# A change to a kernel

A Trainium2 kernel in Tile. Each change is traced through the code before it is run; then its result is given, and at the end why.

## The inputs

From the reference program:

~~~python
kernel_name = 'mk_conv_attn_hybrid_d2_conv_nhwc384_2615e8'
~~~

The reference program's inputs, by name, type and shape:

~~~text
x: float32 [4, 32, 32, 384]
L0_conv_w_q: float32 [384, 384]
L0_conv_b_q: float32 [384]
L0_conv_w_off0: float32 [3, 3, 64, 384]
L0_conv_b_off0: float32 [384]
L0_conv_ln_g: float32 [384]
L0_conv_ln_b: float32 [384]
L0_conv_w_offp: float32 [64, 2]
L0_conv_w_k: float32 [384, 384]
L0_conv_b_k: float32 [384]
L0_conv_w_v: float32 [384, 384]
L0_conv_b_v: float32 [384]
L0_conv_w_out: float32 [384, 384]
L0_conv_b_out: float32 [384]
L0_conv_rpe: float32 [63, 63, 6]
L1_attn_qkv_w: float32 [384, 1152]
L1_attn_qkv_b: float32 [1152]
L1_attn_proj_w: float32 [384, 384]
L1_attn_proj_b: float32 [384]
L1_attn_lambda_k1: float32 [12, 32]
L1_attn_lambda_v1: float32 [12, 32]
L1_attn_lambda_k2: float32 [12, 32]
L1_attn_lambda_v2: float32 [12, 32]
L1_ffn_gate_w: float32 [384, 4]
L1_ffn_gate_b: float32 [4]
L1_ffn_w1: float32 [4, 384, 1536]
L1_ffn_b1: float32 [4, 1536]
L1_ffn_w2: float32 [4, 1536, 384]
L1_ffn_b2: float32 [4, 384]
~~~

## The kernel

This version passes the check below. Parts that the changes do not touch are left out, as marked.

~~~python
import math
from contextlib import ExitStack
import numpy as np
import concourse.bass as bass
import concourse.tile as tile
from concourse import mybir
from concourse.masks import make_identity
from concourse._compat import with_exitstack
F32 = mybir.dt.float32
I32 = mybir.dt.int32
AF = mybir.ActivationFunctionType
ALU = mybir.AluOpType
AX = mybir.AxisListType
PSUM = bass.MemoryType.PSUM
DRAM = bass.MemoryType.DRAM
P = 128
B, HI, WI, NC = 4, 32, 32, 384
N = HI * WI
NB = N // P
CK = NC // P
G, GC = 6, 64
WP = WI + 2
NPIX = (HI + 1) * WP
R_IN = 25
U_LO = 46
U_N = 96
F_N = 64
WIN = 33
WROWS = 33
H1, D1 = 12, 32
E_N, HID = 4, 1536
HC = HID // P
CAP = N * B + 512
ROWS = E_N * CAP + 2048
PHASES = [(0, 512, 1), (1, 512, 4), (2, 512, 4), (3, 512, 4), (3, 256, 9)]
N_BLK = sum(p[2] for p in PHASES)
def bc(ap, axis, n):
    dims = [list(d) for d in ap.ap]
    dims.insert(axis, [0, n])
    return bass.AP(ap.tensor, ap.offset, dims)
# ... lines 41 to 49 left out
):
    nc = tc.nc
    ctx.enter_context(nc.allow_non_contiguous_dma(reason="images and small vectors"))
    dram = ctx.enter_context(tc.tile_pool(name="dram", bufs=1, space=DRAM))
    const = ctx.enter_context(tc.tile_pool(name="const", bufs=1))
# ... lines 55 to 57 left out
    ident = const.tile([P, P], F32, tag="ident", name="ident")
    make_identity(nc, ident)
    ones = const.tile([P, P], F32, tag="ones", name="ones")
    nc.vector.memset(ones, 1.0)
    BK, BV, BQ, BO = CK, 2 * CK, 3 * CK, 4 * CK
    B1 = BO + G
    NROW = B1 + E_N * HC
    cols = const.tile([P, NROW], F32, tag="cols", name="cols")
    ab_ctx = ExitStack()
    ab = ab_ctx.enter_context(tc.tile_pool(name="ab", bufs=1, side="right"))
    bw = [ab.tile([P, NB, G, 4], F32, tag=f"bw{b}", name=f"bw{b}") for b in range(B)]
    widx = [ab.tile([P, NB, G], I32, tag=f"widx{b}", name=f"widx{b}") for b in range(B)]
    q_d = [dram.tile([CK, P, N], F32, tag=f"q_d{b}", name=f"q_d{b}") for b in range(B)]
    k_d = [dram.tile([CK, P, N], F32, tag=f"k_d{b}", name=f"k_d{b}") for b in range(B)]
    v_d = [dram.tile([N, NC], F32, tag=f"v_d{b}", name=f"v_d{b}") for b in range(B)]
    img = [dram.tile([G * NPIX, 2 * GC], F32, tag=f"img{b}", name=f"img{b}") for b in range(B)]
    x1_d = [dram.tile([N, NC], F32, tag=f"x1_d{b}", name=f"x1_d{b}") for b in range(B)]
    table = dram.tile([G * F_N * U_N, WIN], F32, tag="table", name="table")
    tn_d = dram.tile([B * N, NC], F32, tag="tn_d", name="tn_d")
    tab_d = dram.tile([ROWS, 4], F32, tag="tab_d", name="tab_d")
    b1_d = dram.tile([E_N, P, HC], F32, tag="b1_d", name="b1_d")
    def row_bcast(dst, src):
        nc.scalar.dma_start(dst, bc(src, 0, P))
    def rstd_of(pool, var, eps, shape, name):
        a = pool.tile(shape, F32, tag="rs_a", name=f"{name}_a")
        nc.vector.tensor_scalar(a, var, eps, None, ALU.add)
        r = pool.tile(shape, F32, tag="rs_r", name=f"{name}_r")
        nc.scalar.activation(r, a, AF.Sqrt)
        nc.vector.reciprocal(r, r)
        t = pool.tile(shape, F32, tag="rs_t", name=f"{name}_t")
        nc.vector.tensor_tensor(t, r, r, ALU.mult)
        nc.vector.tensor_tensor(t, t, a, ALU.mult)
        nc.vector.tensor_scalar(t, t, -0.5, 1.5, ALU.mult, ALU.add)
        nc.vector.tensor_tensor(r, r, t, ALU.mult)
        return r
    with tc.tile_pool(name="a_w", bufs=1) as aw, tc.tile_pool(name="a_1", bufs=1) as a1, tc.tile_pool(
        name="a_2", bufs=2
    ) as a2, tc.tile_pool(name="a_s", bufs=2) as asm, tc.tile_pool(
        name="a_mm", bufs=4, space=PSUM
    ) as pmm, tc.tile_pool(name="a_tr", bufs=2, space=PSUM) as ptr, tc.tile_pool(
        name="a_st", bufs=2, space=PSUM
    ) as pst:
        xin = []
        for b in range(B):
            t = a2.tile([P, NB, NC], F32, tag="xin", name=f"x{b}")
            nc.sync.dma_start(t, xs_in[b].rearrange("(k p) c -> p k c", p=P))
            xin.append(t)
        rows = aw.tile([NROW, P], F32, tag="rows", name="rows")
        for at, src, n in (
            (0, b_q, CK),
            (BK, b_k, CK),
            (BV, b_v, CK),
            (BQ, qkv_b[0:NC], CK),
        ):
# ... lines 112 to 117 left out
        pt = ptr.tile([P, 512], F32, tag="tr", name="pt_rows")
# ... lines 119 to 121 left out
        wq = aw.tile([P, CK, NC], F32, tag="wq", name="wq")
        nc.sync.dma_start(wq, w_q.rearrange("(a p) d -> p a d", p=P))
        wc = aw.tile([P, 9, CK, GC], F32, tag="wc", name="wc")
# ... lines 125 to 128 left out
        wk = aw.tile([P, CK, NC], F32, tag="wk", name="wk")
        nc.sync.dma_start(wk, w_k.rearrange("(a p) d -> p a d", p=P))
        wv = aw.tile([P, CK, NC], F32, tag="wv", name="wv")
        nc.sync.dma_start(wv, w_v.rearrange("(a p) d -> p a d", p=P))
        lng = aw.tile([P, NC], F32, tag="lng", name="lng")
        row_bcast(lng, ln_g)
        lnb = aw.tile([P, NC], F32, tag="lnb", name="lnb")
        row_bcast(lnb, ln_b)
        wp = aw.tile([P, GC, 2], F32, tag="wp", name="wp")
        row_bcast(wp.rearrange("p c t -> p (c t)"), w_offp.rearrange("c t -> (c t)"))
        ref = aw.tile([P, NB, 2], F32, tag="ref", name="ref")
        nc.scalar.dma_start(ref, c_ref)
        base = aw.tile([P, 2, G], F32, tag="base", name="base")
        nc.scalar.dma_start(base, c_base)
        up = aw.tile([R_IN, U_N], F32, tag="up", name="up")
        nc.gpsimd.dma_start(up, c_up)
        r_sb = aw.tile([R_IN, R_IN, G], F32, tag="r_sb", name="r_sb")
        nc.gpsimd.dma_start(r_sb, rpe[0:R_IN, 0:R_IN, :])
        pu = pmm.tile([P, 512], F32, tag="mm", name="pu")
# ... lines 148 to 150 left out
        u1 = aw.tile([U_N, G, R_IN], F32, tag="u1", name="u1")
# ... lines 152 to 154 left out
        uh = aw.tile([U_N, G, R_IN], F32, tag="uh", name="uh")
        nc.vector.tensor_scalar(uh, u1, 0.5, None, ALU.mult)
        u2 = aw.tile([U_N, G // 2, U_N, 2], F32, tag="u2", name="u2")
# ... lines 158 to 168 left out
        for g in range(G // 2):
            sh = aw.tile([P, U_N, WIN], F32, tag="sh", name=f"sh{g}")
            uf = u2[:, g].rearrange("u v h -> u (v h)")
            for j0 in range(0, WIN, 5):
                n = min(5, WIN - j0)
                pt = ptr.tile([P, 512], F32, tag="tr", name=f"pt_sh{g}_{j0}")
# ... lines 175 to 188 left out
        zero = aw.tile([G, GC], F32, tag="zero", name="zero")
        nc.gpsimd.memset(zero, 0.0)
        def image(b):
            return img[b].rearrange("(g y x) (e c) -> g y x e c", g=G, y=HI + 1, e=2)
# ... lines 193 to 200 left out
        def transposed(dst, src, name):
            for c in range(CK):
                pt = ptr.tile([P, 512], F32, tag="tr", name=f"pt_{name}_{c}")
                for k in range(4):
                    nc.tensor.transpose(
                        pt[:, k * P : (k + 1) * P], src[:, k, c * P : (c + 1) * P], ident
                    )
                nc.scalar.copy(dst[:, c, :], pt)
        def front(b):
            xt = xin[b]
            inv = 1.0 / (N * (NC // 32))
            def group_mean(src, name):
                ps = pst.tile([P, 512], F32, tag="st", name=f"ps_{name}")
                for k in range(NB):
                    r0 = 32 * (k % 4)
                    nc.tensor.matmul(
                        ps[r0 : r0 + 32, :NC], ones[:, :32], src(k), start=(k < 4), stop=(k >= 4)
                    )
                m = asm.tile([P, 32], F32, tag="gm", name=name)
# ... lines 220 to 222 left out
                ps = pst.tile([P, 512], F32, tag="st", name=f"ps2_{name}")
                nc.tensor.matmul(ps[:, :32], ones, m, start=True, stop=True)
                nc.vector.tensor_scalar(m, ps[:, :32], inv / 32.0, None, ALU.mult)
                return m
            def by_group(t):
                return t.rearrange("p k (g c) -> p k g c", c=12)
            def of_group(m):
                return bc(bc(m[:, :], 1, NB), 3, 12)
            m = group_mean(lambda k: xt[:, k, :], f"gmean{b}")
            yield
            xn = a1.tile([P, NB, NC], F32, tag="xn", name=f"xn{b}")
            nc.vector.tensor_tensor(by_group(xn), by_group(xt), of_group(m), ALU.subtract)
            sq = []
            for f in range(2):
                t = a2.tile([P, NB // 2, NC], F32, tag="half", bufs=1, name=f"sq{b}_{f}")
                nc.scalar.activation(t, xn[:, 4 * f : 4 * f + 4, :], AF.Square)
                sq.append(t)
            yield
            va = group_mean(lambda k: sq[k // 4][:, k % 4, :], f"gvar{b}")
            r = rstd_of(asm, va, 1e-5, [P, 32], f"grstd{b}")
            nc.vector.tensor_tensor(by_group(xn), by_group(xn), of_group(r), ALU.mult)
            yield
            xnT = a1.tile([P, CK, N], F32, tag="T", name=f"xnT{b}")
            for k0 in range(0, NB, 4):
                transposed(xnT[:, :, k0 * P : (k0 + 4) * P], xn[:, k0 : k0 + 4, :], f"xn{b}_{k0}")
            yield
            qpad = a1.tile([P, CK, WP, WP], F32, tag="qpad", name=f"qpad{b}")
            nc.gpsimd.memset(qpad, 0.0)
            for c in range(CK):
                for f in range(2):
                    ps = pmm.tile([P, 512], F32, tag="mm", name=f"psq{b}_{c}_{f}")
# ... lines 254 to 267 left out
                    qt = a2.tile([P, 512], F32, tag="kt", name=f"qt{b}_{c}_{f}")
                    nc.scalar.activation(qt, ps, AF.Identity, bias=cols[:, c : c + 1])
                    nc.sync.dma_start(q_d[b][c][:, f * 512 : (f + 1) * 512], qt)
                yield
            iv = image(b).rearrange("g y x e c -> y x e g c")
            for k in range(NB):
                for r4 in range(4):
                    for e in range(2):
                        nc.sync.dma_start(
                            iv[1 + 4 * k + r4 - e, 1 : WP - 1, e, :, :],
                            xn[32 * r4 : 32 * r4 + 32, k, :].rearrange("p (g c) -> p g c", c=GC),
                        )
            yield
            o = a1.tile([P, NB, NC], F32, tag="o", name=f"o{b}")
            oh = o.rearrange("p (f j) c -> p j f c", f=2)
            for c in range(CK):
                ps = [pmm.tile([P, 512], F32, tag="mm", name=f"pso{b}_{c}_{s}") for s in range(2)]
                for t in range(9):
                    dy, dx = divmod(t, 3)
                    for s in range(2):
                        half = slice(s * GC, (s + 1) * GC)
                        for f in range(2):
                            nc.tensor.matmul(
                                ps[s][f * GC : (f + 1) * GC, :],
                                wc[half, t, c, :],
                                qpad[half, c, 16 * f + dy : 16 * f + dy + 16, dx : dx + WI],
                                start=(t == 0),
                                stop=(t == 8),
                            )
                yield
                for s in range(2):
                    at = BO + 2 * c + s
                    oT = a2.tile([P, 512], F32, tag="oT", name=f"oT{b}_{c}_{s}")
                    nc.scalar.activation(oT, ps[s], AF.Identity, bias=cols[:, at : at + 1])
                    pt = ptr.tile([P, 512], F32, tag="tr", name=f"pt_o{b}_{c}_{s}")
                    for j in range(4):
                        nc.tensor.transpose(
                            pt[:, j * P : (j + 1) * P], oT[:, j * P : (j + 1) * P], ident
                        )
                    c0 = c * P + s * GC
                    nc.scalar.copy(
                        oh[:, :, :, c0 : c0 + GC], pt.rearrange("p (j f c) -> p j f c", j=4, f=2)
                    )
                yield
            mv = asm.tile([P, NB, 2], F32, tag="mv", name=f"omv{b}")
            for k in range(NB):
                st = asm.tile([P, 6], F32, tag="bn", name=f"obn{b}_{k}")
# ... lines 315 to 317 left out
        def tail(b):
            o, mv = normed[b]
            r = rstd_of(asm, mv[:, :, 1], 0.001, [P, NB], f"orstd{b}")
            mr = asm.tile([P, NB], F32, tag="mr", name=f"omr{b}")
# ... lines 322 to 328 left out
            nc.scalar.activation(o, o, AF.Gelu)
            yield
            off = asm.tile([P, NB, G, 2], F32, tag="off", name=f"off{b}")
            for t in range(2):
                for f in range(2):
                    blocks = slice(4 * f, 4 * f + 4)
                    pr = a2.tile([P, NB // 2, NC], F32, tag="half", bufs=1, name=f"pr{b}_{t}_{f}")
                    nc.vector.tensor_tensor(
# ... lines 337 to 343 left out
                    )
            yield
            nc.scalar.activation(off, off, AF.Tanh)
            pos = asm.tile([P, NB, G, 2], F32, tag="pos", name=f"pos{b}")
            nc.vector.tensor_scalar(pos, off, HI / 2.0, None, ALU.mult)
            nc.vector.tensor_tensor(pos, pos, bc(ref[:, :, :], 2, G), ALU.add)
            def floor(dst, src, name):
                i = asm.tile([P, NB, G, 2], I32, tag="fl_i", name=f"{name}_i")
                nc.vector.tensor_copy(i, src)
                nc.vector.tensor_copy(dst, i)
                gt = asm.tile([P, NB, G, 2], F32, tag="fl_g", name=f"{name}_g")
                nc.vector.tensor_tensor(gt, dst, src, ALU.is_gt)
                nc.vector.tensor_tensor(dst, dst, gt, ALU.subtract)
            w = asm.tile([P, NB, G, 2], F32, tag="w", name=f"w{b}")
            nc.vector.tensor_scalar(w, pos, 0.5, None, ALU.add)
            fl = asm.tile([P, NB, G, 2], F32, tag="fl", name=f"fl{b}")
# ... lines 360 to 363 left out
            w1_ = asm.tile([P, NB, G, 2], F32, tag="w1", name=f"w1{b}")
            nc.vector.tensor_scalar(w1_, w, -1.0, 1.0, ALU.mult, ALU.add)
            w4 = asm.tile([P, NB, G, 2, 2], F32, tag="w4", name=f"w4{b}")
            for s_ in range(2):
                for e in range(2):
                    nc.vector.tensor_tensor(
                        w4[:, :, :, s_, e], (w if s_ else w1_)[:, :, :, 0], (w if e else w1_)[:, :, :, 1],
                        ALU.mult,
                    )
            ad = asm.tile([P, NB, G], F32, tag="ad", name=f"ad{b}")
# ... lines 374 to 377 left out
            pidx = asm.tile([P, NB, G], I32, tag="pidx", name=f"pidx{b}")
            nc.vector.tensor_copy(pidx, ad)
            s = asm.tile([P, NB, G, 2], F32, tag="s", name=f"s{b}")
            nc.vector.tensor_scalar(s, pos, -1.0, 1.0, ALU.mult, ALU.add)
            nc.vector.tensor_scalar(s, s, float(-U_LO), float(F_N - 1 - U_LO), ALU.max, ALU.min)
            fs = asm.tile([P, NB, G, 2], F32, tag="fs", name=f"fs{b}")
# ... lines 384 to 394 left out
            for f in range(2):
                xs = a2.tile([P, NB // 2, NC], F32, tag="xs", name=f"xs{b}_{f}")
                for k4 in range(4):
                    k = 4 * f + k4
                    ga = a2.tile([P, G, 2, 2 * GC], F32, tag="ga", name=f"ga{b}_{k}")
                    for g in range(G):
                        nc.gpsimd.indirect_dma_start(
                            out=ga[:, g].rearrange("p s c -> p (s c)"),
                            out_offset=None,
# ... lines 404 to 412 left out
                    d = a2.tile([P, G, 2 * GC], F32, tag="d", name=f"d{b}_{k}")
                    nc.vector.tensor_tensor(d, ga[:, :, 0, :], ga[:, :, 1, :], ALU.add)
                    xk = xs[:, k4, :].rearrange("p (g c) -> p g c", c=GC)
                    nc.vector.tensor_tensor(xk, d[:, :, :GC], d[:, :, GC:], ALU.add)
                    yield
                xsT = a2.tile([P, CK, 512], F32, tag="xsT", name=f"xsT{b}_{f}")
                transposed(xsT, xs, f"xs{b}_{f}")
                for c in range(CK):
                    ps = pmm.tile([P, 512], F32, tag="mm", name=f"psk{b}_{c}_{f}")
# ... lines 422 to 429 left out
                    kt = a2.tile([P, 512], F32, tag="kt", name=f"kt{b}_{c}_{f}")
                    nc.scalar.activation(
                        kt, ps, AF.Identity, scale=GC**-0.5, bias=cols[:, BK + c : BK + c + 1]
                    )
                    nc.sync.dma_start(k_d[b][c][:, f * 512 : (f + 1) * 512], kt)
                for k4 in range(4):
                    k = 4 * f + k4
                    ps = pmm.tile([P, 512], F32, tag="mm", name=f"psv{b}_{k}")
# ... lines 438 to 445 left out
                    vt = a2.tile([P, NC], F32, tag="vt", name=f"vt{b}_{k}")
                    nc.scalar.copy(vt, ps[:, :NC])
                    nc.sync.dma_start(v_d[b][k * P : (k + 1) * P, :], vt)
                yield
        normed = {}
        for b in range(B + 1):
            ahead = front(b) if b < B else iter(())
            behind = tail(b - 1) if b > 0 else iter(())
            left = True
            while left:
                left = False
                for part in (ahead, ahead, behind):
                    left = next(part, part) is not part or left
    with tc.tile_pool(name="b_w", bufs=1) as bwp, tc.tile_pool(name="b_qkv", bufs=2) as bq, tc.tile_pool(
        name="b_win", bufs=4
    ) as bwin, tc.tile_pool(name="b_t", bufs=3) as bt, tc.tile_pool(name="b_o", bufs=3) as bo_, tc.tile_pool(
        name="b_s", bufs=6
    ) as bS, tc.tile_pool(name="b_m", bufs=2) as bm, tc.tile_pool(name="b_ao", bufs=1) as bao, tc.tile_pool(
        name="b_y", bufs=3
    ) as by, tc.tile_pool(name="b_ps", bufs=1, space=PSUM) as bps:
        wo = bwp.tile([P, CK, NC], F32, tag="wo", name="wo")
        nc.scalar.dma_start(wo, w_out.rearrange("(a p) d -> p a d", p=P))
        bo = bwp.tile([P, NC], F32, tag="bo", name="bo")
        row_bcast(bo, b_out)
        va = []
        for par in range(2):
            t = bwp.tile([P, NB, P], F32, tag=f"va{par}", name=f"va{par}")
            r0 = (1 - par) * GC
            nc.gpsimd.memset(t[:, :, r0 : r0 + GC], 1.0)
            va.append(t)
        table_ap = table[:, :]
        blank = bwp.tile([P, ROWS // P, 4], F32, tag="blank", name="blank")
        nc.gpsimd.memset(blank, 0.0)
        nc.gpsimd.memset(blank[:, :, 1], float(2 * B * N))
        nc.sync.dma_start(tab_d.rearrange("(p k) c -> p k c", p=P), blank)
        nc.sync.dma_start(
            b1_d.rearrange("e p a -> p e a"), cols[:, B1:NROW].rearrange("p (e a) -> p e a", e=E_N)
        )
        units = [(b, h) for b in range(B) for h in range(G)]
        ao = {}
        heads = {}
        ready = {}
        def load_v(u):
            b, h = u
            r0 = (h % 2) * GC
            nc.sync.dma_start(
                va[h % 2][:, :, r0 : r0 + GC],
                v_d[b][:, h * GC : (h + 1) * GC].rearrange("(k p) c -> p k c", p=P),
            )
        def lerp(u):
            b, h = u
            c, r0 = h // 2, (h % 2) * GC
            q = bq.tile([P, N], F32, tag="q", name=f"q{b}_{h}")
            k = bq.tile([P, NB // 2, P], F32, tag="k", name=f"k{b}_{h}")
            ks = k_d[b][c][r0 : r0 + GC, :].rearrange("p (a e j) -> p a e j", e=2, j=P)
            for e in range(2):
                half = slice(e * GC, (e + 1) * GC)
                nc.sync.dma_start(q[half, :], q_d[b][c][r0 : r0 + GC, :])
                nc.sync.dma_start(k[half], ks[:, :, e, :])
            S = []
            m = None
            for kp in range(NB // 2):
                ts, os_ = [], []
                for e in range(2):
                    nb = 2 * kp + e
                    win = bwin.tile([P, WROWS * WIN], F32, tag="win", name=f"win{b}_{h}_{nb}")
                    nc.gpsimd.indirect_dma_start(
                        out=win,
                        out_offset=None,
# ... lines 515 to 518 left out
                    t = bt.tile([P, HI, WIN], F32, tag="t", name=f"t{b}_{h}_{nb}")
# ... lines 520 to 522 left out
                    o = bo_.tile([P, HI, WI], F32, tag="o", name=f"o{b}_{h}_{nb}")
                    nc.scalar.activation(o, t[:, :, 0:WI], AF.Copy, scale=wt[2])
                    ts.append(t)
                    os_.append(o.rearrange("p y x -> p (y x)"))
                ps = [
                    bps.tile([P, N], F32, tag=f"s{e}", name=f"ps{b}_{h}_{2 * kp + e}") for e in range(2)
                ]
                for f in range(2):
                    cols_ = slice(f * 512, (f + 1) * 512)
                    for e in range(2):
                        half = slice(e * GC, (e + 1) * GC)
                        nc.tensor.matmul(
                            ps[e][:, cols_], k[half, kp, :], q[half, cols_], start=True, stop=False
                        )
                for e in range(2):
                    for f in range(2):
                        cols_ = slice(f * 512, (f + 1) * 512)
                        nc.tensor.matmul(ps[e][:, cols_], ident, os_[e][:, cols_], start=False, stop=True)
                st = bS.tile([P, 2, N], F32, tag="S", name=f"S{b}_{h}_{kp}")
                for e in range(2):
                    nc.vector.scalar_tensor_tensor(
                        st[:, e, :].rearrange("p (y x) -> p y x", x=WI),
                        ts[e][:, :, 1:WIN],
                        bw[b][:, 2 * kp + e, h, 3:4],
                        ps[e].rearrange("p (y x) -> p y x", x=WI),
                        ALU.mult,
                        ALU.add,
                    )
                S.append(st)
                if kp == 1:
                    m = bm.tile([P, 2, N], F32, tag="m", name=f"m{b}_{h}")
                    nc.vector.tensor_tensor(m, S[0], S[1], ALU.max)
                elif kp > 1:
                    nc.vector.tensor_tensor(m, m, S[kp], ALU.max)
                if kp == NB // 2 - 1:
                    nc.vector.tensor_tensor(m[:, 0, :], m[:, 0, :], m[:, 1, :], ALU.max)
                    ready[u] = S, m
                yield
        def spread(ps, col):
            for j in range(NB):
                a = col[:, j : j + 1]
                nc.tensor.matmul(
                    ps[:, j * P : (j + 1) * P],
                    bass.AP(a.tensor, a.offset, [list(a.ap[0]), [0, P]]),
                    ident,
                    start=True,
                    stop=True,
                )
        def highest(u):
            b, h = u
            m = ready[u][1]
            pm = bps.tile([P, NB, P], F32, tag="x", name=f"pm{b}_{h}")
            for j in range(NB):
                nc.tensor.transpose(pm[:, j, :], m[:, 0, j * P : (j + 1) * P], ident)
            nm = bm.tile([P, NB], F32, tag="nm", name=f"nm{b}_{h}")
            nc.vector.tensor_reduce(nm, pm, AX.X, ALU.max, negate=True)
            return nm
        later = []
        def one_later():
            if later:
                later.pop(0)()
        def soft(u, nm):
            b, h = u
            S, _ = ready.pop(u)
            pb = bps.tile([P, N], F32, tag="x", name=f"pb{b}_{h}")
            spread(pb, nm)
            pbs = bm.tile([P, N], F32, tag="pbs", bufs=1, name=f"pbs{b}_{h}")
            nc.scalar.copy(pbs, pb)
            yield
            po = [bps.tile([P, 512], F32, tag=f"o{f}", name=f"po{b}_{h}_{f}") for f in range(2)]
            for kp in range(NB // 2):
                nc.vector.tensor_tensor(S[kp], S[kp], bc((pbs if kp else pb)[:, :], 1, 2), ALU.add)
                nc.scalar.activation(S[kp], S[kp], AF.Exp)
                for e in range(2):
                    for f in range(2):
                        nc.tensor.matmul(
                            po[f],
                            va[h % 2][:, 2 * kp + e, :],
                            S[kp][:, e, f * 512 : (f + 1) * 512],
                            start=(kp == 0 and e == 0),
                            stop=(kp == NB // 2 - 1 and e == 1),
                        )
                if kp == NB // 2 - 1:
                    av = by.tile([P, N], F32, tag="av", bufs=2, name=f"av{b}_{h}")
                    for f in range(2):
                        nc.scalar.copy(av[:, f * 512 : (f + 1) * 512], po[f])
                    outputs(u, av)
                yield
        def outputs(u, av):
            b, h = u
            r0 = (h % 2) * GC
            def scaled():
                pr = bps.tile([P, NB, P], F32, tag="x", name=f"pr{b}_{h}")
                for j in range(NB):
                    nc.tensor.transpose(pr[:, j, :], av[:, j * P : (j + 1) * P], ident)
                ri = bm.tile([P, NB], F32, tag="ri", name=f"ri{b}_{h}")
                nc.vector.reciprocal(ri, pr[:, :, GC - r0])
                if h % 2 == 0:
                    heads[b] = bao.tile([P, NB, P], F32, tag="at", name=f"at{b}_{h}")
                nc.vector.tensor_tensor(
                    heads[b][:, :, r0 : r0 + GC], pr[:, :, r0 : r0 + GC], bc(ri[:, :], 2, GC), ALU.mult
                )
            def turned():
                if h == 1:
                    ao[b] = bao.tile([P, CK, N], F32, tag="ao", name=f"ao{b}")
                at = heads[b]
                pi = bps.tile([P, N], F32, tag="x", name=f"pi{b}_{h}")
                for j in range(NB):
                    nc.tensor.transpose(pi[:, j * P : (j + 1) * P], at[:, j, :], ident)
                at_ = BV + h // 2
                nc.scalar.activation(
                    ao[b][:, h // 2, :], pi, AF.Identity, bias=cols[:, at_ : at_ + 1]
                )
            def projected(j):
                py = bps.tile([P, 2, 512], F32, tag="x", name=f"y{b}_{j}")
                rows_ = slice(2 * j * P, (2 * j + 2) * P)
                xk = by.tile([P, 2, NC], F32, tag="xk", bufs=2, name=f"xk{b}_{j}")
                nc.sync.dma_start(xk, xs_in[b, rows_, :].rearrange("(k p) c -> p k c", p=P))
                nc.gpsimd.tensor_tensor(xk, xk, bc(bo[:, :], 1, 2), ALU.add)
                for i in range(2):
                    k = 2 * j + i
# ... lines 644 to 651 left out
                nc.vector.tensor_tensor(xk, py[:, :, :NC], xk, ALU.add)
                nc.sync.dma_start(x1_d[b][rows_, :].rearrange("(k p) c -> p k c", p=P), xk)
            later.append(scaled)
            if h % 2:
                later.append(turned)
            if h == G - 1:
                for j in range(NB // 2):
                    later.append(lambda j=j: projected(j))
        load_v(units[0])
        load_v(units[1])
        gens = {}
        def scores(i):
            if i < len(units):
                if i not in gens:
                    gens[i] = lerp(units[i])
                next(gens[i], None)
        for _ in range(NB // 2):
            scores(0)
        scores(1)
        nm = highest(units[0])
        for i, u in enumerate(units):
            part = soft(u, nm)
            next(part)
            scores(i + 1)
            for kp in range(NB // 2 - 1):
                next(part)
                one_later()
                if kp < 2:
                    scores(i + 1)
                    one_later()
            if i + 1 < len(units):
                scores(i + 2)
                nm = highest(units[i + 1])
            next(part)
            if i + 2 < len(units):
                load_v(units[i + 2])
        while later:
            one_later()
    ab_ctx.close()
    xpool = ctx.enter_context(tc.tile_pool(name="x", bufs=1))
    xb = []
    for b in range(B):
        t = xpool.tile([P, NB, NC], F32, tag=f"x{b}", name=f"xr{b}")
        nc.sync.dma_start(t, x1_d[b].rearrange("(k p) c -> p k c", p=P))
        xb.append(t)
    cw_ctx = ExitStack()
    cw = cw_ctx.enter_context(tc.tile_pool(name="c_w", bufs=1))
    qkvw = cw.tile([P, CK, 3 * NC], F32, tag="qkvw", name="qkvw")
    nc.scalar.dma_start(qkvw, qkv_w.rearrange("(a p) d -> p a d", p=P))
    projw = cw.tile([P, CK, NC], F32, tag="projw", name="projw")
    nc.scalar.dma_start(projw, proj_w.rearrange("(a p) d -> p a d", p=P))
    bkv = cw.tile([P, 2 * NC], F32, tag="bkv", name="bkv")
    row_bcast(bkv, qkv_b[NC : 3 * NC])
    bproj = cw.tile([P, NC], F32, tag="bproj", name="bproj")
    row_bcast(bproj, proj_b)
    gm = cw.tile([P, CK, P], F32, tag="gm", name="gm")
    nc.scalar.dma_start(gm, bc(c_gauss, 1, CK))
    lam = []
    for n, (lk, lv) in enumerate(((lam_k1, lam_v1), (lam_k2, lam_v2))):
        lt = []
        for src in (lk, lv):
            t = cw.tile([P, CK, D1], F32, tag=f"lam{len(lt)}", name=f"lam{n}_{len(lt)}")
            for c in range(CK):
                nc.scalar.dma_start(t[:, c, :], bc(src[4 * c : 4 * c + 4, :], 1, D1))
            lt.append(t)
        nc.vector.tensor_tensor(lt[0], lt[0], lt[1], ALU.mult)
        s = cw.tile([P, CK], F32, tag=f"lams{n}", name=f"lams{n}")
        nc.vector.tensor_reduce(s, lt[0], AX.X, ALU.add)
        nc.scalar.activation(s, s, AF.Exp)
        lam.append(s)
    lf = cw.tile([P, CK], F32, tag="lf", name="lf")
    nc.vector.tensor_tensor(lf, lam[0], lam[1], ALU.subtract)
# ... lines 724 to 727 left out
    dw0 = ctx.enter_context(tc.tile_pool(name="d_w0", bufs=1, side="right"))
    ds0 = ctx.enter_context(tc.tile_pool(name="d_s0", bufs=1, side="right"))
    rt = ctx.enter_context(tc.tile_pool(name="rt", bufs=1, side="right"))
    tri = rt.tile([P, P], F32, tag="tri", name="tri")
    nc.gpsimd.affine_select(
        tri, ones, pattern=[[1, P]], compare_op=ALU.is_gt, fill=0.0, base=0, channel_multiplier=-1
    )
    gw = rt.tile([P, CK, E_N], F32, tag="gw", name="gw")
    nc.scalar.dma_start(gw, gate_w.rearrange("(a p) e -> p a e", p=P))
    gb = rt.tile([P, E_N], F32, tag="gb", name="gb")
    row_bcast(gb, gate_b)
    ent = [rt.tile([P, NB, 2, 4], F32, tag=f"ent{b}", name=f"ent{b}") for b in range(B)]
    tok = rt.tile([P, NB], I32, tag="tok", name="tok")
    nc.gpsimd.iota(tok, pattern=[[P, NB]], base=0, channel_multiplier=1)
    for b in range(B):
        for s_ in range(2):
# ... lines 744 to 746 left out
    run = rt.tile([P, E_N], F32, tag="run", name="run")
    at = rt.tile([P, E_N], F32, tag="at", name="at")
    for e in range(E_N):
        nc.gpsimd.memset(run[:, e : e + 1], float(e * CAP))
        nc.gpsimd.memset(at[:, e : e + 1], float(e * CAP))
    num = rt.tile([1, 16], F32, tag="num", name="num")
    num_i = rt.tile([1, 16], I32, tag="num_i", name="num_i")
    nc.gpsimd.iota(num_i, pattern=[[1, 16]], base=0, channel_multiplier=0)
    nc.vector.tensor_copy(num, num_i)
    btab = rt.tile([1, N_BLK, 2], I32, tag="btab", name="btab")
    def apart(group, i_, reason):
        tc.declare_no_dep(i_.ins, group=group, reason=reason)
        tc.add_to_no_dep_group(group, i_.ins)
    blocks = [(b, size) for b, size, n in PHASES for _ in range(n)]
    SP = [mybir.EngineType.SP]
    def fetch(i, pool, small):
# ... lines 763 to 772 left out
        en = small.tile([P, 4, 4], F32, tag="en", name=f"en{i}")
        nc.sync.dma_start(
            en[:, : size // P, :], tab_d[bass.DynSlice(r, size), :].rearrange("(p k) c -> p k c", p=P)
        )
        ei = small.tile([P, 4, 2], I32, tag="ei", name=f"ei{i}")
        nc.vector.tensor_copy(ei[:, : size // P], en[:, : size // P, 0:2])
        xr = small.tile([P, 4, NC], F32, tag="xr", name=f"xr{i}")
        for k in range(size // P):
            nc.gpsimd.indirect_dma_start(
                out=xr[:, k, :],
                out_offset=None,
# ... lines 784 to 786 left out
        t1 = pool.tile([P, CK, HID], F32, tag="w1", name=f"w1_{i}")
        nc.sync.dma_start(
            t1, w1[bass.DynSlice(e, 1)].rearrange("o (a p) d -> p (o a) d", p=P)
        )
        t2 = pool.tile([P, HC, NC], F32, tag="w2", name=f"w2_{i}")
        nc.sync.dma_start(
            t2, w2[bass.DynSlice(e, 1)].rearrange("o (a p) d -> p (o a) d", p=P)
        )
        c1_ = small.tile([P, HC], F32, tag="b1c", name=f"b1c{i}")
        nc.sync.dma_start(c1_, b1_d[bass.DynSlice(e, 1)].rearrange("o p a -> (o p) a"))
        r2 = small.tile([P, NC], F32, tag="b2r", name=f"b2r{i}")
        nc.sync.dma_start(r2, bc(b2[bass.DynSlice(e, 1)].rearrange("o c -> (o c)"), 0, P))
        return dict(size=size, en=en, ei=ei, xr=xr, w1=t1, w2=t2, b1=c1_, b2=r2)
    def turn(d, i, pool, dtr):
        d["xT"] = xT = pool.tile([P, CK, 512], F32, tag="dxT", name=f"d_xT{i}")
        for c in range(CK):
            pt = dtr.tile([P, 512], F32, tag="tr", name=f"e_tr{i}_{c}")
            for k in range(d["size"] // P):
                nc.tensor.transpose(
                    pt[:, k * P : (k + 1) * P], d["xr"][:, k, c * P : (c + 1) * P], ident
                )
            nc.vector.tensor_copy(xT[:, c, : d["size"]], pt[:, : d["size"]])
    def layer_norm(pool, small, b, name):
        mv = small.tile([P, NB, 2], F32, tag="mv", name=f"{name}mv{b}")
        for k in range(NB):
            st = small.tile([P, 6], F32, tag="bn", name=f"{name}bn{b}_{k}")
# ... lines 813 to 815 left out
        for k in range(NB):
            t = pool.tile([P, NC], F32, tag="ln", name=f"{name}{b}_{k}")
            nc.vector.tensor_scalar(
                t, xb[b][:, k, :], mv[:, k, 0:1], r[:, k : k + 1], ALU.subtract, ALU.mult
            )
            yield k, t
    with tc.tile_pool(name="c_1", bufs=1) as c1, tc.tile_pool(name="c_2", bufs=2) as c2, tc.tile_pool(
        name="c_s", bufs=2
    ) as cs, tc.tile_pool(name="c_mm", bufs=4, space=PSUM) as cmm, tc.tile_pool(
        name="c_tr", bufs=2, space=PSUM
    ) as ctr, tc.tile_pool(name="c_a", bufs=1, space=PSUM) as ca, tc.tile_pool(
        name="c_g", bufs=1, space=PSUM
    ) as cg:
        def gate(b):
            nc.sync.dma_start(out_t[b].rearrange("(k p) c -> p k c", p=P), xb[b])
            tn = c1.tile([P, NB, NC], F32, tag="tn", name=f"tn{b}")
            pg = cg.tile([P, 3, NB, E_N], F32, tag="g", name=f"pg{b}")
            mv = cs.tile([P, NB, 2], F32, tag="mv", name=f"d_lnmv{b}")
            for k in range(NB):
                st = cs.tile([P, 6], F32, tag="bn", name=f"d_lnbn{b}_{k}")
# ... lines 836 to 838 left out
            for k in range(NB):
# ... lines 840 to 842 left out
                pt = ctr.tile([P, CK, P], F32, tag="tr", name=f"d_tr{b}_{k}")
                for c in range(CK):
                    nc.tensor.transpose(pt[:, c, :], tn[:, k, c * P : (c + 1) * P], ident)
                tT = c2.tile([P, CK, P], F32, tag="tT", name=f"d_tT{b}_{k}")
                nc.scalar.copy(tT, pt)
                for c in range(CK):
                    nc.tensor.matmul(
                        pg[:, 0, k, :], tT[:, c, :], gw[:, c, :], start=(c == 0), stop=(c == CK - 1)
                    )
                yield
            nc.sync.dma_start(tn_d[b * N : (b + 1) * N, :].rearrange("(k p) c -> p k c", p=P), tn)
            sc = cs.tile([P, NB, E_N], F32, tag="sc", name=f"sc{b}")
            nc.vector.tensor_tensor(sc, pg[:, 0], bc(gb[:, :], 1, NB), ALU.add)
            mx = cs.tile([P, NB], F32, tag="mx", name=f"mx{b}")
# ... lines 857 to 862 left out
            cnt = cs.tile([P, NB, E_N], F32, tag="cnt", name=f"cnt{b}")
            gt = cs.tile([P, NB], F32, tag="gt", name=f"gt{b}")
            for e in range(E_N):
                first = True
                for j in range(E_N):
                    if j == e:
                        continue
                    dst = cnt[:, :, e] if first else gt
                    nc.vector.tensor_tensor(
                        dst, sc[:, :, j], sc[:, :, e], ALU.is_ge if j < e else ALU.is_gt
                    )
                    if not first:
                        nc.vector.tensor_tensor(cnt[:, :, e], cnt[:, :, e], gt, ALU.add)
                    first = False
            yield
            nc.vector.tensor_scalar(cnt, cnt, 1.5, None, ALU.is_lt)
            nc.vector.tensor_tensor(sc, sc, cnt, ALU.mult)
# ... lines 880 to 882 left out
            nc.vector.tensor_tensor(sc, sc, bc(mx[:, :], 2, E_N), ALU.mult)
            yield
            nc.tensor.matmul(pg[:, 1], tri, cnt, start=True, stop=True)
            nc.tensor.matmul(pg[:, 2], ones, cnt, start=True, stop=True)
            pre = cs.tile([P, NB, E_N], F32, tag="pre", name=f"pre{b}")
            nc.vector.tensor_copy(pre[:, 0, :], run)
# ... lines 889 to 891 left out
            nc.vector.tensor_tensor(pre, pre, pg[:, 1], ALU.add)
            yield
            sel = cs.tile([P, 2, NB, E_N], F32, tag="sel", name=f"sel{b}")
            nc.vector.memset(sel[:, 1, :, 0], 0.0)
# ... lines 896 to 901 left out
            for s_ in range(2):
                t = cs.tile([P, NB, E_N], F32, tag="selt", name=f"selt{b}_{s_}")
                nc.vector.tensor_tensor(t, sel[:, s_], pre, ALU.mult)
                sl = cs.tile([P, NB], F32, tag="sl", name=f"sl{b}_{s_}")
                nc.vector.tensor_reduce(sl, t, AX.X, ALU.add)
                si = cs.tile([P, NB], I32, tag=f"si{s_}", name=f"si{b}_{s_}")
                nc.vector.tensor_copy(si, sl)
                slots.append(si)
                t = cs.tile([P, NB, E_N], F32, tag="selt", name=f"selw{b}_{s_}")
                nc.vector.tensor_tensor(t, sel[:, s_], sc, ALU.mult)
                nc.vector.tensor_reduce(ent[b][:, :, s_, 2], t, AX.X, ALU.add)
            yield
            for k in range(NB):
                for s_ in range(2):
                    i_ = nc.gpsimd.indirect_dma_start(
                        out=tab_d[:, :],
                        out_offset=bass.IndirectOffsetOnAxis(ap=slots[s_][:, k : k + 1], axis=0),
                        in_=ent[b][:, k, s_, :],
                        in_offset=None,
                    )
                    apart("entries", i_, "each entry has a row of its own")
            yield
            i0 = 0
            for ph, size, n in PHASES:
                if ph == b:
                    last = i0 + n == N_BLK
                    s1 = lambda w, nm: cs.tile([1, w], F32, tag=f"r_{nm}", name=f"r_{nm}{i0}")
                    a = s1(E_N, "a")
                    nc.vector.tensor_tensor(a, run[0:1, :], at[0:1, :], ALU.subtract)
                    nc.vector.tensor_scalar(
                        a, a, float(size - 1 if last else 0), 1.0 / size, ALU.add, ALU.mult
                    )
                    ai = cs.tile([1, E_N], I32, tag="r_ai", name=f"r_ai{i0}")
# ... lines 935 to 973 left out
        def lin(b):
            xT = c1.tile([P, CK, N], F32, tag="xT", name=f"c_xT{b}")
            for k, t in layer_norm(c2, cs, b, "c_ln"):
                pt = ctr.tile([P, CK, P], F32, tag="tr", name=f"c_tr{b}_{k}")
# ... lines 978 to 982 left out
            fm = c1.tile([P, NB, 2 * NC], F32, tag="fm", name=f"fm{b}")
            for k in range(NB):
                kv = c2.tile([P, 2 * NC], F32, tag="kv", name=f"kv{b}_{k}")
                for n in range(2):
                    ps = cmm.tile([P, 512], F32, tag="mm", name=f"c_kv{b}_{k}_{n}")
# ... lines 988 to 998 left out
                ex = c2.tile([P, 2 * NC], F32, tag="ex", name=f"ex{b}_{k}")
# ... lines 1000 to 1003 left out
            qT = c1.tile([P, CK, N], F32, tag="qT", name=f"c_qT{b}")
            for c in range(CK):
                for f in range(2):
                    ps = cmm.tile([P, 512], F32, tag="mm", name=f"c_q{b}_{c}_{f}")
# ... lines 1008 to 1024 left out
            pa = ca.tile([P, CK, P], F32, tag="a", name=f"pa{b}")
# ... lines 1026 to 1034 left out
            am = c2.tile([P, CK, P], F32, tag="am", name=f"am{b}")
            nc.vector.tensor_tensor(am, pa, gm, ALU.mult)
            oT = c1.tile([P, CK, N], F32, tag="xT", name=f"c_oT{b}")
            for c in range(CK):
                for f in range(2):
                    ps = cmm.tile([P, 512], F32, tag="mm", name=f"c_o{b}_{c}_{f}")
# ... lines 1041 to 1045 left out
            for k in range(NB):
                ps = cmm.tile([P, 512], F32, tag="mm", name=f"c_y{b}_{k}")
# ... lines 1048 to 1055 left out
                y = c2.tile([P, NC], F32, tag="y", name=f"c_ysb{b}_{k}")
                nc.vector.tensor_tensor(y, ps[:, :NC], bproj, ALU.add)
                nc.vector.tensor_tensor(xb[b][:, k, :], xb[b][:, k, :], y, ALU.add)
        def drain(*parts):
            left = True
            while left:
                left = False
                for part in parts:
                    left = next(part, part) is not part or left
# ... lines 1065 to 1073 left out
    with tc.tile_pool(name="d_w1", bufs=1) as dw1, tc.tile_pool(name="d_s1", bufs=1) as ds1, tc.tile_pool(
        name="d_2", bufs=2
    ) as d2p, tc.tile_pool(
        name="d_h", bufs=3
    ) as dh, tc.tile_pool(
        name="d_ph", bufs=2, space=PSUM
    ) as dph, tc.tile_pool(name="d_tr", bufs=2, space=PSUM) as dtr, tc.tile_pool(
        name="d_acc", bufs=1, space=PSUM
    ) as dacc:
        def hidden(d, hc):
            n = d["size"]
            ph = dph.tile([P, 512], F32, tag="ph", name="ph")
# ... lines 1086 to 1093 left out
            h = dh.tile([P, 512], F32, tag="h", name="h")
# ... lines 1095 to 1099 left out
        for i in range(N_BLK):
            nxt = None
            for hc in range(HC):
# ... lines 1103 to 1111 left out
                if hc == 0:
                    acc = [
                        dacc.tile([P, 512], F32, tag=f"acc{s}", name=f"acc{s}_{i}") for s in range(nk)
# ... lines 1115 to 1123 left out
                if hc == 6:
                    cur["rows"] = rows = d2p.tile([P, 4, NC], F32, tag="rows", name=f"rows{i}")
# ... lines 1126 to 1152 left out
_INS = [
# ... lines 1154 to 1168 left out
        for row, weight in ((k, 0.5 if odd else 1.0), (k + 1, 0.5 if odd else 0.0)):
# ... lines 1170 to 1177 left out
def kernel(**inputs):
# ... lines 1179 to 1183 left out
    for name, value in given.items():
        a = np.ascontiguousarray(value)
        arrays[f"in_{name}"] = a
        args.append(
            nc.dram_tensor(f"in_{name}", a.shape, mybir.dt.from_np(a.dtype), kind="ExternalInput").ap()
        )
    args.append(nc.dram_tensor("out_0", (B, HI, WI, NC), F32, kind="ExternalOutput").ap())
# ... lines 1191 to 1195 left out
~~~

## The check

Each version is built for the chip and then run in the instruction-level simulator with its race detector on. The run must end, and the outputs must be finite and agree with the reference within bounds. A version can fail by a data race, a semaphore race, a deadlock, NaN or inf, wrong values, a read of memory that it has not written, or a refusal by the build. The simulator fills memory that was never written with NaN and refuses most reads of bytes that still belong to an earlier tile. Tile gives a tile its slot at its first write; tiles of one tag take their slots in the order in which the code first writes them, while other ready work may be reordered; a deadlock over slots is found when the kernel is built. The race detector takes semaphore waits and drains, with what follows from them, as order. Queue order serves between TensorE's matmuls and transposes, except in the row-tile case below; on another engine it does not order a compute instruction's write after an earlier compute instruction's read, whatever the distance. It also counts as data races, when nothing orders them, two engines on one PSUM bank and 32-partition quadrant, reads included; two matmuls from different row tiles of one tiling mode into one bank and quadrant; and two Pool instructions in which different Q7 cores both read or both write the same 16 partitions, the cores being counted from each operand's start partition. A wait on an engine's compute instruction covers its earlier compute instructions. Most reads of SBUF or PSUM bytes last written under another tensor's name are refused, padding included.

## Change 1, to the kernel above

~~~diff
--- before.py
+++ after.py
@@ -485,6 +485,9 @@
         ao = {}
         heads = {}
         ready = {}
+        HALF = [slice(e * GC, (e + 1) * GC) for e in range(2)]
+        SYNC = mybir.DependencyInfo(mybir.DependencyClass.Sync, mybir.DependencyReason.DATA)
+        token = bwp.tile([P, 1], F32, tag="token", name="token")
         def load_v(u):
             b, h = u
             r0 = (h % 2) * GC
@@ -496,12 +499,11 @@
             b, h = u
             c, r0 = h // 2, (h % 2) * GC
             q = bq.tile([P, N], F32, tag="q", name=f"q{b}_{h}")
-            k = bq.tile([P, NB // 2, P], F32, tag="k", name=f"k{b}_{h}")
-            ks = k_d[b][c][r0 : r0 + GC, :].rearrange("p (a e j) -> p a e j", e=2, j=P)
+            k = bq.tile([P, NB, GC], F32, tag="k", name=f"k{b}_{h}")
+            ks = k_d[b][c][r0 : r0 + GC, :].rearrange("p (a e j) -> p a e j", e=2, j=GC)
             for e in range(2):
-                half = slice(e * GC, (e + 1) * GC)
-                nc.sync.dma_start(q[half, :], q_d[b][c][r0 : r0 + GC, :])
-                nc.sync.dma_start(k[half], ks[:, :, e, :])
+                nc.sync.dma_start(q[HALF[e], :], q_d[b][c][r0 : r0 + GC, :])
+                nc.sync.dma_start(k[HALF[e]], ks[:, :, 1 - e, :])
             S = []
             m = None
             for kp in range(NB // 2):
@@ -524,20 +526,31 @@
                     nc.scalar.activation(o, t[:, :, 0:WI], AF.Copy, scale=wt[2])
                     ts.append(t)
                     os_.append(o.rearrange("p y x -> p (y x)"))
-                ps = [
-                    bps.tile([P, N], F32, tag=f"s{e}", name=f"ps{b}_{h}_{2 * kp + e}") for e in range(2)
-                ]
-                for f in range(2):
-                    cols_ = slice(f * 512, (f + 1) * 512)
-                    for e in range(2):
-                        half = slice(e * GC, (e + 1) * GC)
-                        nc.tensor.matmul(
-                            ps[e][:, cols_], k[half, kp, :], q[half, cols_], start=True, stop=False
-                        )
-                for e in range(2):
+                pst = bps.tile([P, 2, N], F32, tag="s", name=f"ps{b}_{h}_{kp}")
+                ps = [pst[:, e, :] for e in range(2)]
+                parts_ = []
+                for step in range(2):
+                    e, d = 1 - step, step
                     for f in range(2):
                         cols_ = slice(f * 512, (f + 1) * 512)
-                        nc.tensor.matmul(ps[e][:, cols_], ident, os_[e][:, cols_], start=False, stop=True)
+                        for r in range(2):
+                            parts_.append(nc.tensor.matmul(
+                                ps[e][HALF[1 - r], cols_], k[HALF[r], 2 * kp + e, :], q[HALF[r], cols_],
+                                start=(step == 0), stop=(step == 1),
+                            ))
+                        for r in range(2):
+                            parts_.append(nc.tensor.matmul(
+                                ps[d][HALF[r], cols_], ident[HALF[r], HALF[r]], os_[d][HALF[r], cols_],
+                                start=(step == 0), stop=(step == 1),
+                            ))
+                    if step == 0:
+                        turn_ = nc.gpsimd.memset(token, 0.0)
+                        for i_ in parts_:
+                            tc.add_manual_dep(turn_.ins, i_.ins.name, SYNC, reason="first quarters")
+                        parts_ = []
+                        yield
+                for i_ in parts_:
+                    tc.add_manual_dep(i_.ins, turn_.ins.name, SYNC, reason="second quarters")
                 st = bS.tile([P, 2, N], F32, tag="S", name=f"S{b}_{h}_{kp}")
                 for e in range(2):
                     nc.vector.scalar_tensor_tensor(
@@ -593,8 +606,10 @@
             for kp in range(NB // 2):
                 nc.vector.tensor_tensor(S[kp], S[kp], bc((pbs if kp else pb)[:, :], 1, 2), ALU.add)
                 nc.scalar.activation(S[kp], S[kp], AF.Exp)
-                for e in range(2):
-                    for f in range(2):
+                for f in range(2):
+                    if f:
+                        yield
+                    for e in range(2):
                         nc.tensor.matmul(
                             po[f],
                             va[h % 2][:, 2 * kp + e, :],
@@ -665,24 +680,32 @@
                 if i not in gens:
                     gens[i] = lerp(units[i])
                 next(gens[i], None)
-        for _ in range(NB // 2):
-            scores(0)
-        scores(1)
+        for i, n in ((0, NB // 2), (1, 1)):
+            for _ in range(n):
+                scores(i)
+                scores(i)
         nm = highest(units[0])
         for i, u in enumerate(units):
             part = soft(u, nm)
+            scores(i + 1)
             next(part)
             scores(i + 1)
-            for kp in range(NB // 2 - 1):
-                next(part)
-                one_later()
-                if kp < 2:
-                    scores(i + 1)
+            for kp in range(NB // 2):
+                j = i + 1 if kp < NB // 2 - 1 else i + 2
+                if kp:
+                    scores(j)
+                    next(part)
+                    scores(j)
+                    if kp < NB // 2 - 1:
+                        one_later()
+                    elif i + 1 < len(units):
+                        nm = highest(units[i + 1])
+                    next(part)
+                else:
+                    next(part)
+                    next(part)
+                if kp < NB // 2 - 1:
                     one_later()
-            if i + 1 < len(units):
-                scores(i + 2)
-                nm = highest(units[i + 1])
-            next(part)
             if i + 2 < len(units):
                 load_v(units[i + 2])
         while later:
~~~

### Trace

1. Hunks in order.
- Hunk 1: adds `HALF` (0:64, 64:128), a `SYNC` dependency kind and an SBUF tile `token` [128,1] in `bwp`.
- Hunk 2: `k` becomes [128, 8, 64] from [128, 4, 128]; `ks` is cut with j=64; `k[HALF[e]]` is loaded from `ks[:, :, 1 - e, :]`.
- Hunk 3: PSUM tags `s0`, `s1` become one tag `s` of [128, 2, 1024]; the score and bias matmuls become 64x64 tiles in two steps; a Pool `memset(token)` and manual edges stand between the steps; one more `yield`.
- Hunk 4: in `soft` the loops over `e` and `f` swap, with a `yield` between f=0 and f=1.
- Hunk 5: the driver calls `scores`, `next(part)`, `one_later`, `highest` in a new order.

2. Key layout. Key index is a·128 + e·64 + j, a = 0..7. Partitions 0:64 of `k` get e=1 (keys 64..127 of block a); partitions 64:128 get e=0 (keys 0..63). Both halves are written before use. The matmul for r=0 uses `k[0:64, nb]`, keys 64..127, and writes `ps[e][HALF[1]]`, partitions 64..127. For r=1, keys 0..63 go to partitions 0..63. Output partition equals key within the block nb = 2kp+e, as `os_` and `va` expect. `q` holds the same 64 channels in both halves. Bytes of `k` per partition: 8·64·4 = 2048, unchanged.

3. Accumulation. `pst` is 2048 fp32 per partition, 4 banks: (e,f) = (0,0),(0,1),(1,0),(1,1). With `x` (2) and `o0`, `o1` (2) the total is 8, as before.
- Step 0 (e=1, d=0): QK starts in banks (1,f); the bias matmul starts in banks (0,f).
- Step 1 (e=0, d=1): QK of block 2kp adds into (0,f); the bias `os_[1]` adds into (1,f).
Each bank has two `start=True` matmuls, on partitions 0:64 and 64:128. Does the second clear the first's bits? The Trainium skill, PSUM — Partial Sum Buffer, states that a first matmul clears bits over the bank only on the quadrants it writes. Quadrants 0,1 and 2,3 are separate, so both halves keep their bits. `ident[HALF[r], HALF[r]]` is a 64x64 identity, and it starts on the same partition as `os_[d][HALF[r]]`. Each `ps[e]` ends as QK of block 2kp+e plus `os_[e]`.

4. Row tiles per bank and quadrant pair (row tile = start partition of the operands).
- Step 0, bank (1,f): row 0 writes partitions 64:128, row 64 writes 0:64. Bank (0,f): row 0 writes 0:64, row 64 writes 64:128. No bank and quadrant gets two row tiles within the step.
- Step 1, bank (0,f): row 0 writes 64:128, which row 64 wrote in step 0; row 64 writes 0:64, which row 0 wrote. Bank (1,f) is crossed in the same way.
So every quadrant pair changes row tile between steps, and queue order does not serve. The same page warns that two row tiles on one bank and quadrant collide. What orders them? `add_manual_dep(turn_.ins, i_.ins.name, SYNC)` for all eight step-0 matmuls, and `add_manual_dep(i_.ins, turn_.ins.name, SYNC)` for all eight step-1 matmuls. Read as "the first argument waits on the named one", the chain is step 0 → Pool memset → step 1 by semaphores. `parts_ = []` is reset after step 0, so the second list holds step-1 matmuls only. Read the other way, the chain would oppose the PSUM write-after-write order and form a cycle. The first argument is the instruction object and the second a name of an already traced instruction in both calls, which fits the first reading.

5. Next trip. Step 0 of kp+1 in bank (1,f) has row 0 on 64:128, where step 1 of kp had row 64. Tag `s` has one slot; the new tile's first write waits for release of the old one, which follows both `scalar_tensor_tensor` reads, which wait on step 1. That order is by semaphore. Both readers of `pst` are on VectorE, so no second reader engine is on those banks.

6. `token`. Only written, by full-tile Pool memsets; each Q7 core writes its own 16 partitions from start partition 0. Successive memsets are also chained: memset n → step 1 → VectorE reads → next step 0 → memset n+1. Does the memset block the Pool queue in a cycle? It waits on step 0, which needs `os_[0]` of this kp, whose `win` gathers were traced earlier. Nothing it needs stands later on Pool.

7. Driver counts. `lerp` now yields 8 times, `soft` 1 + 2·4 = 9 times. Prologue: 8 calls for unit 0 (`ready[0]` set before the eighth yield), 2 for unit 1 (kp0). In trip i: 2 calls for i+1 (kp1), then kp=1 gives kp2, kp=2 gives kp3 and `ready[i+1]`, kp=3 gives kp0 of i+2, then `highest(units[i+1])`. `next(part)` count: 1 + 2 + 2·3 = 9; the ninth runs f=1 of kp=3, the `av` copies and `outputs`. For i=22, `scores(24)` is skipped; for i=23 `highest` is skipped too.

8. Slots of `S` (6). At entry: S(i,0..3), S(i+1,0), then S(i+1,1): six. S(i+1,2) is written at kp=1's second `scores`, after both halves of soft kp=0 were traced; S(i,0) is free. S(i+1,3) follows kp=1, S(i+2,0) follows kp=2. Each `next(part)` between the halves touches only older `S`. `t` and `o` (3 slots) hold 2 per kp, and the next kp begins only after the reads at step 1. `q`, `k` (2 slots): unit i+2 loads after unit i finished.

9. Tag `x` (one slot). `pb` is read by the copy to `pbs` and by kp=0's first `next(part)`. The first `one_later()` of the trip comes after both kp=0 calls, so the reads precede the next `x` tile. The `scores` calls between use tag `s`. `pm` is written and reduced inside `highest`. `nm` (2 slots) is read by `spread` in the next trip.

10. `later` queue. Calls per trip: 1 + 2 + 2 + 0 = 5, equal to the old 3 + 2. After h=5 six items queue; five run in the h=0 trip, leaving `projected(3)`. The h=1 trip runs it, then `scaled` of h=0. `av` (2 slots): av of h=0 is read in that trip, before av of h=2 is written. `ao` of b+1 is first written in the h=2 trip, after `projected(3)` read the old one. `at` is rewritten only after `turned` ran.

11. `po[f]`. `start` at kp=0, e=0 and `stop` at kp=3, e=1 still fall once per bank; each `po[f]` has its own bank, and no interleaved matmul writes `o0` or `o1`. `load_v(units[i + 2])` is traced after the last `va` read of unit i. Lines 515–518 and 520–522 of `lerp` and 644–651 of `projected` are left out; their operands do not change.

12. Weighing. Values, slot order and bank count hold on the printed lines. The riskiest new access is the step-1 matmul from the opposite row tile into a quadrant pair written in step 0; the two `add_manual_dep` loops through `turn_` close it. The remaining exposure is how the builder treats those edges between TensorE and Pool. The forecast is a pass.

Verdict before the run: it passes the check (chance of passing: 72 in 100).

### Result

The version passed the check. It also gave the right result on a Trainium2 chip.

## Why change 1 passed

A near version failed with a data race:

~~~text
PsumBankConflict: PSUM bank conflict (core 0): PE WRITE(ps0_0_0_3589) and the earlier PE WRITE(ps0_0_0_3589) both use PSUM bank 0, partitions 64-95, and nothing orders them: the earlier instruction is PE instruction #1136 and engine PE is only synchronized with PE instructions through #1133. PSUM collision: two Tensor Engine matmuls from different row tiles (stationary operands at SBUF partitions 64 and 0, tiling mode 64x64) write the same PSUM bank quadrant (partitions 64-127 and 64-127) without ordering. The PE array runs different row tiles of one tiling mode concurrently; on trn2 this is NRT error 1004 (PSUM_COLLISION) at 4 or more fp32 columns per matmul and silently wrong sums at 1-2 c [cut]
~~~

From that version to this one (the hunks that bear on the fault; 3 others are left out):

~~~diff
--- before.py
+++ after.py
@@ -487,4 +487,6 @@
         ready = {}
         HALF = [slice(e * GC, (e + 1) * GC) for e in range(2)]
+        SYNC = mybir.DependencyInfo(mybir.DependencyClass.Sync, mybir.DependencyReason.DATA)
+        token = bwp.tile([P, 1], F32, tag="token", name="token")
         def load_v(u):
             b, h = u
@@ -525,7 +527,7 @@
                     ts.append(t)
                     os_.append(o.rearrange("p y x -> p (y x)"))
-                ps = [
-                    bps.tile([P, N], F32, tag=f"s{e}", name=f"ps{b}_{h}_{2 * kp + e}") for e in range(2)
-                ]
+                pst = bps.tile([P, 2, N], F32, tag="s", name=f"ps{b}_{h}_{kp}")
+                ps = [pst[:, e, :] for e in range(2)]
+                parts_ = []
                 for step in range(2):
                     e, d = 1 - step, step
~~~

The risk lies in the 64x64 matmuls in `lerp`. For `ps[0]` and f=0, step 0 (where d=0) runs `ps[d][HALF[r], cols_]` with r=1: its stationary operand `ident[HALF[r], HALF[r]]` starts at SBUF partition 64 and it writes PSUM partitions 64:128. Step 1 runs `ps[e][HALF[1 - r], cols_]` with r=0: `k[HALF[r], ...]` starts at partition 0 and writes the same partitions of the same bank.

The rule is in the Trainium skill, PSUM — Partial Sum Buffer, and the message agrees with it: two TensorE writes from different row tiles of one tiling mode into one bank and quadrant collide, and software must order them.

The near version had only queue order there. Its message names `ps0_0_0`, bank 0, stationary partitions 64 and 0, and outputs 64-127, likely this pair. At 512 columns the message points to error 1004 on the chip (not run).

The matmul lines quoted above stand in the passing version. There `turn_ = nc.gpsimd.memset(token, 0.0)` and the two `add_manual_dep` loops with `SYNC` place all eight step-0 matmuls before the memset and all eight step-1 matmuls after it. Between trips, the single slot of tag `s` is released only after both `scalar_tensor_tensor` reads. The chip run gave the right result.

The trace in hindsight. The forecast was right. Step 4 decided it: it listed the change of row tile between the two steps on every quadrant pair, including the bank (0,f), partitions 64:128 case that the near version's message matches, and closed it with the chain through `turn_`. Step 4's reading of the argument order of `add_manual_dep` was an inference about the builder; the clean race check settles that the edges order step 0 before step 1, which was the doubt left in step 12. Step 11's remark that the operands "do not change" rested on left-out lines of `lerp` and `projected`.

To carry over. When an accumulation is split into 64x64 matmuls, list for each PSUM bank and quadrant the start partition of every writer's stationary operand. Where it changes between two writes of one tiling mode, look for a semaphore-carrying edge between them, since TensorE queue order does not cover it.
